# Attention-weighted message product in the second layer's segment-sum loop, moved between engines

A Trainium2 kernel in raw Bass, reviewed for correctness before it was run.

## The reference

~~~python
import numpy as np
import jax
import jax.numpy as jnp
def _softmax(x, axis=-1):
    return jax.nn.softmax(x, axis=axis)
def _gelu(x):
    return jax.nn.gelu(x, approximate=True)
def _silu(x):
    return jax.nn.silu(x)
def _sigmoid(x):
    return jax.nn.sigmoid(x)
def _layernorm(x, axis=-1, eps=1e-05):
    m = jnp.mean(x, axis=axis, keepdims=True)
    v = jnp.var(x, axis=axis, keepdims=True)
    return (x - m) / jnp.sqrt(v + eps)
def _scatter_add(tgt, idx, src, axis=0):
    return tgt.at[idx].add(src)
def _segment_sum(src, seg, n):
    return jax.ops.segment_sum(src, seg, n)
kernel_name = 'mk_gnn_resnorm_d4_gnn_r16_85355c'
def setup_inputs(seed: int=0):
    np.random.seed(seed)
    _w = jnp.asarray
    def _rec_inputs():
        import jax
        import jax.numpy as jnp
        _gk = jax.random.key(seed)
        x = -0.0005121 + 1.001 * jax.random.normal(jax.random.fold_in(_gk, 1), (3125, 64), jnp.float32)
        _s = jax.random.randint(jax.random.fold_in(_gk, 2), (50000,), 0, 3125, jnp.int32)
        _d = jax.random.randint(jax.random.fold_in(_gk, 3), (50000,), 0, 3125, jnp.int32)
        _loop = jnp.arange(3125, dtype=jnp.int32)
        src = jnp.concatenate([_s, _d, _loop])
        dst = jnp.concatenate([_d, _s, _loop])
        _o = jnp.argsort(dst, stable=True)
        src = src[_o]
        dst = dst[_o]
        edge_attr_16 = 0.000196303 + 1.00016 * jax.random.normal(jax.random.fold_in(_gk, 11), (103125, 16), jnp.float32)
        edge_attr_64 = 1.36993e-05 + 0.999972 * jax.random.normal(jax.random.fold_in(_gk, 12), (103125, 64), jnp.float32)
        edge_attr_9 = 0.000739051 + 0.999958 * jax.random.normal(jax.random.fold_in(_gk, 13), (103125, 9), jnp.float32)
        return (x, src, dst, edge_attr_16, edge_attr_64, edge_attr_9)
    x, src, dst, edge_attr_16, edge_attr_64, edge_attr_9 = _rec_inputs()
    def _L0_gnn_setup():
        import jax, jax.numpy as jnp
        import numpy as np
        N = 3125
        E = 50000
        IN_NF = 64
        HID = 128
        OUT_NF = 64
        L = 4
        EH = HID // 2
        C = 1.0
        def _w(k, shape):
            return jax.random.normal(k, shape, dtype=jnp.float32) / np.sqrt(shape[-2]).astype(np.float32)
        key = jax.random.key(seed)
        ks = jax.random.split(key, 10)
        h = jax.random.normal(ks[0], (N, IN_NF), dtype=jnp.float32)
        edges = jax.random.randint(ks[1], (2, E), 0, N, dtype=jnp.int32)
        return {'h': h, 'edges': edges, 'W_in': _w(ks[2], (IN_NF, HID)), 'b_in': jnp.zeros((HID,), jnp.float32), 'eW1': _w(ks[3], (L, 2 * HID, EH)), 'eb1': jnp.zeros((L, EH), jnp.float32), 'eW2': _w(ks[4], (L, EH, EH)), 'eb2': jnp.zeros((L, EH), jnp.float32), 'nW1': _w(ks[5], (L, HID + EH, HID)), 'nb1': jnp.zeros((L, HID), jnp.float32), 'nW2': _w(ks[6], (L, HID, HID)), 'nb2': jnp.zeros((L, HID), jnp.float32), 'W_out': _w(ks[7], (HID, OUT_NF)), 'b_out': jnp.zeros((OUT_NF,), jnp.float32)}
    _L0_gnn_all = _L0_gnn_setup()
    _L0_gnn_in = {k: v for k, v in _L0_gnn_all.items() if k in ('W_in', 'b_in', 'eW1', 'eb1', 'eW2', 'eb2', 'nW1', 'nb1', 'nW2', 'nb2', 'W_out', 'b_out')}
    del _L0_gnn_all
    def _L1_gnn_setup():
        import jax, jax.numpy as jnp
        import numpy as np
        N, E = (625, 20000)
        D, S, HE = (64, 9, 64)
        H, DQK, DV = (8, 16, 16)
        OK, OV = (H * DQK, H * DV)
        EPS_BN = 1e-05
        def tensor_product(x_e, sh, w, C):
            acc = sh[:, 0:1] * (x_e @ C[:, 0, :])
            for s in range(1, S):
                acc = acc + sh[:, s:s + 1] * (x_e @ C[:, s, :])
            return acc * w
        def mlp2(x, w1, b1, w2, b2):
            return jax.nn.relu(x @ w1 + b1) @ w2 + b2
        key = jax.random.key(seed)
        ks = jax.random.split(key, 20)
        g = lambda k, shape, fan: jax.random.normal(k, shape, jnp.float32) / np.float32(np.sqrt(fan))
        return {'tfn_features': jax.random.normal(ks[0], (N, D), jnp.float32), 'edge_features': jax.random.normal(ks[1], (E, HE), jnp.float32), 'edge_sh': jax.random.normal(ks[2], (E, S), jnp.float32), 'Wq': g(ks[3], (D, OK), D), 'Cqk': g(ks[4], (D, S, OK), D * S), 'Cv': g(ks[5], (D, S, OV), D * S), 'k_w1': g(ks[6], (HE, HE), HE), 'k_b1': jnp.zeros((HE,), jnp.float32), 'k_w2': g(ks[7], (HE, OK), HE), 'k_b2': jnp.zeros((OK,), jnp.float32), 'v_w1': g(ks[8], (HE, HE), HE), 'v_b1': jnp.zeros((HE,), jnp.float32), 'v_w2': g(ks[9], (HE, OV), HE), 'v_b2': jnp.zeros((OV,), jnp.float32), 'W_out': g(ks[10], (OV, D), OV), 'W_self': g(ks[11], (D, D), D), 'gamma': jnp.ones((D,), jnp.float32), 'beta': jnp.zeros((D,), jnp.float32), 'edge_index': jax.random.randint(ks[12], (2, E), 0, N, dtype=jnp.int32)}
    _L1_gnn_all = _L1_gnn_setup()
    _L1_gnn_in = {k: v for k, v in _L1_gnn_all.items() if k in ('Wq', 'Cqk', 'Cv', 'k_w1', 'k_b1', 'k_w2', 'k_b2', 'v_w1', 'v_b1', 'v_w2', 'v_b2', 'W_out', 'W_self', 'gamma', 'beta')}
    del _L1_gnn_all
    def _L2_gnn_setup():
        import jax, jax.numpy as jnp
        import numpy as np
        N_NODES = 6250
        N_EDGES = 100000
        HIDDEN = 64
        EDGE_DIM = 16
        key = jax.random.key(seed)
        ks = jax.random.split(key, 9)
        x = jax.random.normal(ks[0], (N_NODES, HIDDEN), dtype=jnp.float32)
        edge_index = jax.random.randint(ks[1], (2, N_EDGES), 0, N_NODES, dtype=jnp.int32)
        edge_attr = jax.random.normal(ks[2], (N_EDGES, EDGE_DIM), dtype=jnp.float32)
        s1 = 1.0 / np.sqrt(HIDDEN * 2 + EDGE_DIM)
        s2 = 1.0 / np.sqrt(HIDDEN)
        s3 = 1.0 / np.sqrt(HIDDEN * 2)
        W1 = jax.random.uniform(ks[3], (HIDDEN * 2 + EDGE_DIM, HIDDEN), jnp.float32, -s1, s1)
        b1 = jax.random.uniform(ks[4], (HIDDEN,), jnp.float32, -s1, s1)
        W2 = jax.random.uniform(ks[5], (HIDDEN, HIDDEN), jnp.float32, -s2, s2)
        b2 = jax.random.uniform(ks[6], (HIDDEN,), jnp.float32, -s2, s2)
        W3 = jax.random.uniform(ks[7], (HIDDEN * 2, HIDDEN), jnp.float32, -s3, s3)
        b3 = jax.random.uniform(ks[8], (HIDDEN,), jnp.float32, -s3, s3)
        return {'x': x, 'edge_index': edge_index, 'edge_attr': edge_attr, 'W1': W1, 'b1': b1, 'W2': W2, 'b2': b2, 'W3': W3, 'b3': b3}
    _L2_gnn_all = _L2_gnn_setup()
    _L2_gnn_in = {k: v for k, v in _L2_gnn_all.items() if k in ('W1', 'b1', 'W2', 'b2', 'W3', 'b3')}
    del _L2_gnn_all
    def _L3_gnn_setup():
        import jax, jax.numpy as jnp
        import numpy as np
        N_NODES = 6250
        N_EDGES = 100000
        D_FEAT = 64
        key = jax.random.key(seed)
        k1, k2 = jax.random.split(key)
        x = jax.random.normal(k1, (N_NODES, D_FEAT), dtype=jnp.float32)
        edge_index = jax.random.randint(k2, (2, N_EDGES), 0, N_NODES, dtype=jnp.int64)
        return {'x': x, 'edge_index': edge_index}
    _L3_gnn_all = _L3_gnn_setup()
    _L3_gnn_in = {k: v for k, v in _L3_gnn_all.items() if k in ()}
    del _L3_gnn_all
    return {'x': x, 'src': src, 'dst': dst, 'edge_attr_16': edge_attr_16, 'edge_attr_64': edge_attr_64, 'edge_attr_9': edge_attr_9, 'L0_gnn_W_in': _L0_gnn_in['W_in'], 'L0_gnn_b_in': _L0_gnn_in['b_in'], 'L0_gnn_eW1': _L0_gnn_in['eW1'], 'L0_gnn_eb1': _L0_gnn_in['eb1'], 'L0_gnn_eW2': _L0_gnn_in['eW2'], 'L0_gnn_eb2': _L0_gnn_in['eb2'], 'L0_gnn_nW1': _L0_gnn_in['nW1'], 'L0_gnn_nb1': _L0_gnn_in['nb1'], 'L0_gnn_nW2': _L0_gnn_in['nW2'], 'L0_gnn_nb2': _L0_gnn_in['nb2'], 'L0_gnn_W_out': _L0_gnn_in['W_out'], 'L0_gnn_b_out': _L0_gnn_in['b_out'], 'L1_gnn_Wq': _L1_gnn_in['Wq'], 'L1_gnn_Cqk': _L1_gnn_in['Cqk'], 'L1_gnn_Cv': _L1_gnn_in['Cv'], 'L1_gnn_k_w1': _L1_gnn_in['k_w1'], 'L1_gnn_k_b1': _L1_gnn_in['k_b1'], 'L1_gnn_k_w2': _L1_gnn_in['k_w2'], 'L1_gnn_k_b2': _L1_gnn_in['k_b2'], 'L1_gnn_v_w1': _L1_gnn_in['v_w1'], 'L1_gnn_v_b1': _L1_gnn_in['v_b1'], 'L1_gnn_v_w2': _L1_gnn_in['v_w2'], 'L1_gnn_v_b2': _L1_gnn_in['v_b2'], 'L1_gnn_W_out': _L1_gnn_in['W_out'], 'L1_gnn_W_self': _L1_gnn_in['W_self'], 'L1_gnn_gamma': _L1_gnn_in['gamma'], 'L1_gnn_beta': _L1_gnn_in['beta'], 'L2_gnn_W1': _L2_gnn_in['W1'], 'L2_gnn_b1': _L2_gnn_in['b1'], 'L2_gnn_W2': _L2_gnn_in['W2'], 'L2_gnn_b2': _L2_gnn_in['b2'], 'L2_gnn_W3': _L2_gnn_in['W3'], 'L2_gnn_b3': _L2_gnn_in['b3']}
def reference(x, src, dst, edge_attr_16, edge_attr_64, edge_attr_9, L0_gnn_W_in, L0_gnn_b_in, L0_gnn_eW1, L0_gnn_eb1, L0_gnn_eW2, L0_gnn_eb2, L0_gnn_nW1, L0_gnn_nb1, L0_gnn_nW2, L0_gnn_nb2, L0_gnn_W_out, L0_gnn_b_out, L1_gnn_Wq, L1_gnn_Cqk, L1_gnn_Cv, L1_gnn_k_w1, L1_gnn_k_b1, L1_gnn_k_w2, L1_gnn_k_b2, L1_gnn_v_w1, L1_gnn_v_b1, L1_gnn_v_w2, L1_gnn_v_b2, L1_gnn_W_out, L1_gnn_W_self, L1_gnn_gamma, L1_gnn_beta, L2_gnn_W1, L2_gnn_b1, L2_gnn_W2, L2_gnn_b2, L2_gnn_W3, L2_gnn_b3):
    import jax
    import jax.numpy as jnp
    def _L0_gnn_ref(h, edges, W_in, b_in, eW1, eb1, eW2, eb2, nW1, nb1, nW2, nb2, W_out, b_out):
        import jax, jax.numpy as jnp
        import numpy as np
        N = 3125
        E = 50000
        IN_NF = 64
        HID = 128
        OUT_NF = 64
        L = 4
        EH = HID // 2
        C = 1.0
        def _w(k, shape):
            return jax.random.normal(k, shape, dtype=jnp.float32) / np.sqrt(shape[-2]).astype(np.float32)
        row, col = (edges[0], edges[1])
        h = h @ W_in + b_in
        def layer(hc, p):
            w1, b1, w2, b2, m1, c1, m2, c2 = p
            m = jnp.concatenate([hc[row], hc[col]], axis=1)
            m = jax.nn.silu(m @ w1 + b1)
            m = jax.nn.silu(m @ w2 + b2)
            agg = jax.ops.segment_sum(m, row, num_segments=N) * C
            z = jnp.concatenate([hc, agg], axis=1)
            z = jax.nn.silu(z @ m1 + c1)
            z = z @ m2 + c2
            return (hc + z, None)
        h, _ = jax.lax.scan(layer, h, (eW1, eb1, eW2, eb2, nW1, nb1, nW2, nb2))
        return h @ W_out + b_out
    def _L1_gnn_ref(tfn_features, edge_features, edge_sh, Wq, Cqk, Cv, k_w1, k_b1, k_w2, k_b2, v_w1, v_b1, v_w2, v_b2, W_out, W_self, gamma, beta, edge_index):
        import jax, jax.numpy as jnp
        import numpy as np
        N, E = (625, 20000)
        D, S, HE = (64, 9, 64)
        H, DQK, DV = (8, 16, 16)
        OK, OV = (H * DQK, H * DV)
        EPS_BN = 1e-05
        def tensor_product(x_e, sh, w, C):
            acc = sh[:, 0:1] * (x_e @ C[:, 0, :])
            for s in range(1, S):
                acc = acc + sh[:, s:s + 1] * (x_e @ C[:, s, :])
            return acc * w
        def mlp2(x, w1, b1, w2, b2):
            return jax.nn.relu(x @ w1 + b1) @ w2 + b2
        edge_dst, edge_src = (edge_index[0], edge_index[1])
        n = tfn_features.shape[0]
        q = (tfn_features @ Wq).reshape(n, H, DQK)
        x_dst = tfn_features[edge_dst]
        wk = mlp2(edge_features, k_w1, k_b1, k_w2, k_b2)
        wv = mlp2(edge_features, v_w1, v_b1, v_w2, v_b2)
        k = tensor_product(x_dst, edge_sh, wk, Cqk).reshape(-1, H, DQK)
        v = tensor_product(x_dst, edge_sh, wv, Cv).reshape(-1, H, DV)
        attn = jnp.einsum('ehd,ehd->eh', q[edge_src], k)
        amax = jax.ops.segment_max(attn, edge_src, num_segments=n)
        ex = jnp.exp(attn - amax[edge_src])
        denom = jax.ops.segment_sum(ex, edge_src, num_segments=n)
        alpha = ex / (denom[edge_src] + 1e-16)
        upd = jax.ops.segment_sum(v * alpha[..., None], edge_src, num_segments=n)
        upd = upd.reshape(n, OV) @ W_out
        out = tfn_features @ W_self + upd
        mu = out.mean(axis=0)
        var = out.var(axis=0)
        return (out - mu) * jax.lax.rsqrt(var + EPS_BN) * gamma + beta
    def _L2_gnn_ref(x, edge_index, edge_attr, W1, b1, W2, b2, W3, b3):
        import jax, jax.numpy as jnp
        import numpy as np
        N_NODES = 6250
        N_EDGES = 100000
        HIDDEN = 64
        EDGE_DIM = 16
        src, dst = (edge_index[0], edge_index[1])
        m_in = jnp.concatenate([x[src], x[dst], edge_attr], axis=-1)
        h = jax.nn.silu(m_in @ W1 + b1)
        messages = jax.nn.silu(h @ W2 + b2)
        agg = jax.ops.segment_sum(messages, dst, num_segments=x.shape[0])
        node_in = jnp.concatenate([x, agg], axis=-1)
        return jax.nn.silu(node_in @ W3 + b3)
    def _L3_gnn_ref(x, edge_index):
        import jax, jax.numpy as jnp
        import numpy as np
        N_NODES = 6250
        N_EDGES = 100000
        D_FEAT = 64
        from_, to_ = (edge_index[0], edge_index[1])
        n = x.shape[0]
        deg = jax.ops.segment_sum(jnp.ones_like(to_, dtype=x.dtype), to_, num_segments=n)
        deg_inv = jnp.where(deg > 0, 1.0 / jnp.sqrt(deg), 0.0)
        norm = deg_inv[from_] * deg_inv[to_]
        m_j = norm[:, None] * x[from_]
        out = jax.ops.segment_sum(m_j, to_, num_segments=n)
        return out
    edge_index = jnp.stack([src, dst])
    x = _layernorm(x + _L0_gnn_ref(x, edge_index, L0_gnn_W_in, L0_gnn_b_in, L0_gnn_eW1, L0_gnn_eb1, L0_gnn_eW2, L0_gnn_eb2, L0_gnn_nW1, L0_gnn_nb1, L0_gnn_nW2, L0_gnn_nb2, L0_gnn_W_out, L0_gnn_b_out), axis=-1)
    x = _layernorm(x + _L1_gnn_ref(x, edge_attr_64, edge_attr_9, L1_gnn_Wq, L1_gnn_Cqk, L1_gnn_Cv, L1_gnn_k_w1, L1_gnn_k_b1, L1_gnn_k_w2, L1_gnn_k_b2, L1_gnn_v_w1, L1_gnn_v_b1, L1_gnn_v_w2, L1_gnn_v_b2, L1_gnn_W_out, L1_gnn_W_self, L1_gnn_gamma, L1_gnn_beta, edge_index), axis=-1)
    x = _layernorm(x + _L2_gnn_ref(x, edge_index, edge_attr_16, L2_gnn_W1, L2_gnn_b1, L2_gnn_W2, L2_gnn_b2, L2_gnn_W3, L2_gnn_b3), axis=-1)
    x = _layernorm(x + _L3_gnn_ref(x, edge_index), axis=-1)
    return x
_drawn_inputs = setup_inputs
def setup_inputs(seed=0):
    import zlib
    import numpy as np
    out = dict(_drawn_inputs(seed))
    spreads = {'L0_gnn_b_in': (0.0, 0.1),
     'L0_gnn_eb1': (0.0, 0.1),
     'L0_gnn_eb2': (0.0, 0.1),
     'L0_gnn_nb1': (0.0, 0.499),
     'L0_gnn_nb2': (0.0, 0.368),
     'L0_gnn_b_out': (0.0, 0.8),
     'L1_gnn_k_b1': (0.0, 0.1),
     'L1_gnn_k_b2': (0.0, 0.1),
     'L1_gnn_v_b1': (0.0, 0.1),
     'L1_gnn_v_b2': (0.0, 0.1),
     'L1_gnn_gamma': (1.0, 0.2),
     'L1_gnn_beta': (0.0, 0.1)}
    factors = {}
    for name, (base, spread) in spreads.items():
        noise = np.random.default_rng([zlib.crc32(name.encode()), seed]).standard_normal(out[name].shape)
        drawn = base * np.exp(spread * noise) if base else spread * noise
        out[name] = jnp.asarray(drawn.astype(out[name].dtype))
    for name, factor in factors.items():
        out[name] = (out[name] * factor).astype(out[name].dtype)
    return out
~~~

## The kernel before

This version passed the check below.

Parts that the change does not touch are left out, as marked.

~~~python
from contextlib import ExitStack
import concourse.bass as bass
from concourse import mybir
ALU = mybir.AluOpType
ACT = mybir.ActivationFunctionType
AX = mybir.AxisListType
F32 = mybir.dt.float32
BF16 = mybir.dt.bfloat16
I32 = mybir.dt.int32
P = 128
N = 3125
NE = 103125
NB = -(-N // P)
NPAD = NB * P
W = 8
EC = -(-NE // P)
ETAIL = NE - (P - 1) * EC
SC = 13
WHOLE = ((0, P - 16), (P - 16, P - 1))
FC = 62
assert EC % SC == 0 and EC % FC == 0
def groups(per):
    return -(-((NE + NB * (per * P - 1)) // (per * P)) * per // W) * W // per
GT = 4
GE = GT * P
PER = {"s": 1, "d": 1}
TILES = {o: groups(PER[o]) * PER[o] for o in "sd"}
G = TILES["d"] // GT
D = 64
HID = 128
LAYERS = 4
AHEAD = 4
CH = 5
CHN = CH * P
HALF = CHN // 2
NCH = NB // CH
BIG = 1.0e30
NOKEY = 255
A, S = 16, 9
H, HD = 8, 16
OKV = 2 * H * HD
F_OTHER, F_KEY, F_SH, F_ATTR = 0, 1, 2, 2 + S
F_NODE = F_ATTR + A
FD = F_NODE + 1
WD = OKV + FD
CHUNK = -(-TILES["d"] // (2 * (LAYERS - 1) * GT)) * GT
KC = (S - 1) * D // P
XW = D + OKV
assert KC * P == (S - 1) * D
SQ = 4
DQ = P // SQ
assert D == 2 * DQ and KC * SQ == 2 * (S - 1)
AW = H * (HD + 1) + 1
EC8 = -(-EC // W) * W
KQ = 16
MQ = TILES["d"] // KQ
LQ = MQ * P
assert MQ * KQ == TILES["d"] and KQ * H == P
class Signal:
    def __init__(self, nc, ctx, name):
        self.sem = ctx.enter_context(nc.semaphore("s_" + name))
# ... lines 62 to 65 left out
class Turn:
# ... lines 67 to 74 left out
    def buf(self, s, n=2):
        return (self.j - s) % n
    def uses(self, s, n=2):
        return (self.t - s) // n + 1 if self.fixed else self.t * (self.u // n) + (self.j - s) // n + 1
def turns(eng, n, depth, lead, body, unroll=2):
    total = n + depth
    lead = -(-lead // unroll) * unroll
# ... lines 82 to 92 left out
def build(nc, x_in, src_in, dst_in, ea16, ea64, ea9, L0_W_in, L0_b_in, L0_eW1, L0_eb1, L0_eW2, L0_eb2, L0_nW1,
# ... lines 94 to 96 left out
    with ExitStack() as ctx:
# ... lines 98 to 102 left out
        def sb(name, shape, dt=F32):
            return ctx.enter_context(nc.sbuf_tensor(name, shape, dt))
        def dram(name, shape, dt=F32):
            return nc.dram_tensor(name, shape, dt, kind="Internal").ap()
        PS = ctx.enter_context(nc.psum_tensor("psum", [P, 8 * 512], F32))
# ... lines 108 to 198 left out
        def tmp(name, shape, dt=F32):
            return pre.enter_context(nc.sbuf_tensor(name, shape, dt))
        NG = EC // FC
# ... lines 202 to 231 left out
        EW = 4
# ... lines 233 to 242 left out
        def ts(name, shape, dt=F32):
            return sorting.enter_context(nc.sbuf_tensor(name, shape, dt))
# ... lines 245 to 353 left out
        def rows_of_dve(o, at):
            n = TILES[o]
            GC = -(-n // (PER[o] * P))
# ... lines 357 to 382 left out
        def ends_sp(at):
# ... lines 384 to 386 left out
            for b in range(0, NB, CH):
# ... lines 388 to 390 left out
                for t_ in last:
                    filled_d.at(sp.dma_start(wide_rows[:, bass.ds(t_, 1), :], pattern[:].unsqueeze(1)), 16)
        records_s_dve()
        count_dve(src)
# ... lines 395 to 413 left out
        def digits_of(k, s_):
            i, j = k.i(s_), k.buf(s_)
            dve.tensor_tensor(oh_hi[j][:], iota_ps[:, 0:NB].unsqueeze(1).broadcast_to([P, W, NB]),
                              hi8[:, bass.ds(i * W, W)].unsqueeze(2).broadcast_to([P, W, NB]), ALU.is_equal)
            dve.tensor_tensor(oh_lo[j][:], iota_ps.unsqueeze(1).broadcast_to([P, W, P]),
                              lo8[:, bass.ds(i * W, W)].unsqueeze(2).broadcast_to([P, W, P]), ALU.is_equal).then_inc(digits.sem, 1)
        def columns_dve():
            step(dve.tensor_scalar(low_d[:], dst[:], P - 1, None, ALU.bitwise_and))
# ... lines 422 to 455 left out
        def totals_dve():
            def turn(k):
                if k.live(0):
                    if k.has(0, 2):
                        dve.wait_ge(counted.sem, counted.n + k.i(0) - 1)
                    digits_of(k, 0)
            turns(dve, NT8, 1, 3, turn)
        def totals_pe():
            pe.wait_ge(done.sem, done.n)
            pe.nop(nofuse=True)
            cleared.at(pe.matmul(bank[3][:, 0:NB], oh_lo[0][:, 0, :], oh_lo[0][:, 0, 0:NB], start=True, stop=True, skip_group_check=True))
            def turn(k):
                if k.live(0):
# ... lines 469 to 473 left out
                    ins.then_inc(counted.sem, 1)
            turns(pe, NT8, 1, 3, turn)
        def base_dve():
            dve.wait_ge(counted.sem, counted.n)
            step(dve.tensor_copy(cnt[:], bank[3][:, 0:NB]))
        def first_dve():
            dve.wait_ge(gb_rows.sem, gb_rows.n)
            GC = -(-TILES["d"] // (PER["d"] * P))
            step(dve.tensor_copy(blk["d"][:], PS[0:1, 6 * 512:6 * 512 + GC * P]))
            step(dve.tensor_scalar(snap[1][:, W * NB:(W + 1) * NB], first[:], 1.0, None, ALU.add))
        def places_sp():
            def turn(k):
                if k.live(0):
# ... lines 487 to 494 left out
                    sp.dma_start(node_bc[j][:], noderow[bass.ds(i * (W * P), W * P)].partition_broadcast(P)).then_inc(node_in[j].sem, 16)
            turns(sp, NT8, 2, 5, turn)
        def places_pe():
            pe.wait_ge(done.sem, done.n)
            def turn(k):
# ... lines 500 to 509 left out
                if k.live(1):
# ... lines 511 to 514 left out
                    pe.nop(nofuse=True)
                    pe.matmul(bank[4][:, 0:(W + 1) * NB], ident[:], snap[1 - j][:, W * NB:(W + 1) * NB].unsqueeze(1).broadcast_to([P, W + 1, NB]),
                              start=True, stop=True, skip_group_check=True)
                    for t in range(W):
                        ins = pe.matmul(bank[4][:, (t + 1) * NB:(W + 1) * NB], oh_lo[j][:, t, :],
                                        oh_hi[j][:, t, :].unsqueeze(1).broadcast_to([P, W - t, NB]), start=False, stop=True, skip_group_check=True)
                    ins.then_inc(prefixed.sem, 1)
            turns(pe, NT8, 2, 5, turn)
        def places_act():
            def turn(k):
                if k.live(1):
# ... lines 526 to 529 left out
                    act.copy(snap[j][:], bank[4][:, 0:(W + 1) * NB]).then_inc(snapped.sem, 1)
            turns(act, NT8, 2, 5, turn)
        def places_dve():
            def turn(k):
# ... lines 534 to 548 left out
                if k.live(1):
                    i, j = k.i(1), k.buf(1)
                    dve.wait_ge(lo_in[j].sem, lo_in[j].n + k.uses(1) * 16)
                    if k.has(1, 1):
                        dve.wait_ge(gathered.sem, gathered.n + i)
# ... lines 554 to 557 left out
                    dve.wait_ge(column_set.sem, column_set.n + i + 1)
                    dve.wait_ge(node_in[j].sem, node_in[j].n + k.uses(1) * 16)
                    for t in range(W):
                        ins = dve.scalar_tensor_tensor(tied[:, t, :], node_bc[j][:, t * P:(t + 1) * P], nodec[:, t:t + 1], earlier,
                                                       ALU.is_equal, ALU.mult, accum_out=ties[j][:, t:t + 1])
                    ins.then_inc(tie_set.sem, 1)
            turns(dve, NT8, 2, 5, turn)
        cleared, picked, tie_set, column_set = sig("part_added"), sig("silu2"), sig("second"), sig("pre_turned")
        columns_dve()
# ... lines 567 to 625 left out
        def layernorm(t):
            mean = stat[:].unsqueeze(2).broadcast_to([P, NB, D])
            inv = stat2[:].unsqueeze(2).broadcast_to([P, NB, D])
            step(dve.tensor_reduce(stat[:], t[:], AX.X, ALU.add))
            step(dve.tensor_scalar(stat[:], stat[:], 1.0 / D, None, ALU.mult))
# ... lines 631 to 672 left out
        def node_products(of, wide):
# ... lines 674 to 678 left out
            def products_dve():
                for i in range(NCH):
                    dve.wait_ge(product.sem, product.n + i + 1)
                    dve.tensor_tensor(
                        ptab[:, i * CH * D:(i + 1) * CH * D].rearrange("p (b f) -> p b f", f=D), out_of(i)[:, :, 0, :],
                        b1[:].unsqueeze(1).broadcast_to([P, CH, D]), ALU.add).then_inc(p_kept.sem, 1)
            def products_pe():
                for i in range(NCH):
# ... lines 687 to 845 left out
        def factor_pe():
            pe.wait_ge(done.sem, biases_split)
            pe.wait_ge(weights_in.sem, weights_in.n)
            def turn(k):
                if k.t == keys_at:
                    keys_pe("s", table_kept)
                if k.live(5):
# ... lines 853 to 857 left out
                    for h in range(2):
                        pe.matmul(bank[lo + h][:, :], onesb[:], kvb2[:].unsqueeze(1).broadcast_to([3, 2, OKV]), start=True, stop=True)
                    for t in range(EW):
                        ins = pe.matmul(PS[:, lo * 512 + t * OKV:lo * 512 + (t + 1) * OKV], ehid[j][:, t * P:(t + 1) * P], kvw2[:],
# ... lines 862 to 869 left out
                if k.live(3):
# ... lines 871 to 877 left out
                    ins.then_inc(e_turned.sem, 1)
            turns(pe, nf, 5, nf + 5, turn, AHEAD)
        def factor_act():
            act.wait_ge(weights_in.sem, weights_in.n)
            act.wait_ge(row_set.sem, row_set.n)
            act.nop(nofuse=True)
            def turn(k):
# ... lines 885 to 910 left out
                if k.live(3):
# ... lines 912 to 915 left out
                    act.copy(einT[j][:], bank[0][0:D, 0:EW * P]).then_inc(e_turnT.sem, 1)
            turns(act, nf, 5, nf + 5, turn, AHEAD)
        keys_at, records_at = 40, 44
        scatter_s_pool()
# ... lines 920 to 950 left out
        def net_buffers(of):
            stack = ctx.enter_context(ExitStack())
            def nb(name, shape, dt=F32):
                return stack.enter_context(nc.sbuf_tensor(f"{name}_{of}", shape, dt))
# ... lines 955 to 959 left out
        chunk = [chunks.enter_context(nc.sbuf_tensor(f"chunk{j}", [P, CHUNK, FD], F32)) for j in range(2)]
        turnedc = [chunks.enter_context(nc.sbuf_tensor(f"turnedc{j}", [GT * FD, CHUNK // GT * P], F32)) for j in range(2)]
        qst_b = chunks.enter_context(nc.sbuf_tensor("qst_b", [P, CH, D], F32))
        def edge_messages(o, local, feature=None, opening={}):
# ... lines 964 to 972 left out
            def messages_sp():
                def turn(k):
                    if k.live(0):
# ... lines 976 to 982 left out
                        if feature:
# ... lines 984 to 986 left out
                            sp.dma_start(fe[j][:], slot_rows[:, bass.ds(i * (W * FD), W * FD)]).then_inc(feat_in[j].sem, 16)
                turns(sp, n, depth, lead, turn, AHEAD)
            def messages_pool():
                def turn(k):
                    if k.live(0):
# ... lines 992 to 996 left out
                        for c_ in range(W):
                            pool.indirect_dma_start(gx[j][:, c_, :], None, xr, bass.IndirectOffsetOnAxis(ap=gi[j][:, c_:c_ + 1], axis=0)).then_inc(rows_in[j].sem, 16)
                turns(pool, n, depth, lead, turn, AHEAD)
            def messages_pe():
                def turn(k):
# ... lines 1002 to 1010 left out
                    if feature and k.live(3):
                        i, j = k.i(3), k.buf(3)
                        pe.wait_ge(feat_in[j].sem, feat_in[j].n + k.uses(3) * 16)
                        if k.has(3, 1):
                            pe.wait_ge(fe_kept.sem, fe_kept.n + i)
# ... lines 1016 to 1028 left out
                    if k.live(4):
# ... lines 1030 to 1033 left out
                        pe.nop(nofuse=True)
                        pe.matmul(bank[2][:, :], onesb[:], b2[:].unsqueeze(1).broadcast_to([3, W, D]), start=True, stop=True)
                        for q in range(GT):
                            ins = pe.matmul(bank[2][:, q * P:(q + 1) * P], h1[:, q * P:(q + 1) * P], w2[:], start=False, stop=True,
                                            skip_group_check=True)
                        ins.then_inc(second.sem, 1)
                    if k.live(5):
# ... lines 1041 to 1049 left out
                        ins.then_inc(summed.sem, 1)
                turns(pe, n, depth, lead, turn, AHEAD)
            def messages_act():
                def turn(k):
# ... lines 1054 to 1067 left out
                    if k.live(4):
# ... lines 1069 to 1072 left out
                        act.activation(msg[j][:], bank[2][:, :], ACT.Silu).then_inc(silu2.sem, 1)
                turns(act, n, depth, lead, turn, AHEAD)
            def messages_dve():
                def turn(k):
                    if k.live(0):
                        i, j = k.i(0), k.buf(0, AHEAD)
                        if k.has(0, AHEAD):
                            dve.wait_ge(rows_in[j].sem, rows_in[j].n + (k.uses(0, AHEAD) - 1) * (16 * W))
                        dve.tensor_copy(gi[j][:], gidx[o][:, bass.ds(i * W, W)]).then_inc(gi_set.sem, 1)
                    if k.live(3):
                        i, j = k.i(3), k.buf(3)
                        dve.wait_ge(keys_in[j].sem, keys_in[j].n + k.uses(3) * 16)
                        if k.has(3, 1):
                            dve.wait_ge(local_done.sem, local_done.n + i)
                        dve.tensor_scalar(oht[:], kr[j][:], lane[:, 0:1], None, ALU.is_equal).then_inc(oht_set.sem, 1)
                    if k.live(5):
# ... lines 1089 to 1091 left out
                        dve.tensor_tensor(
                            ohs[j][:], node_iota[:].unsqueeze(1).broadcast_to([P, W, P]),
                            key[o][:, bass.ds(i * W, W)].unsqueeze(2).broadcast_to([P, W, P]), ALU.is_equal).then_inc(oh_set.sem, 1)
                    if k.live(6):
                        i, j = k.i(6), k.buf(6)
# ... lines 1097 to 1108 left out
                    if k.live(3):
                        i, j, r = k.i(3), k.buf(3), k.buf(3, AHEAD)
                        dve.wait_ge(local_done.sem, local_done.n + i + 1)
                        dve.wait_ge(rows_in[r].sem, rows_in[r].n + k.uses(3, AHEAD) * (16 * W))
                        if k.has(3, 2):
                            dve.wait_ge(pre_turned.sem, pre_turned.n + i - 1)
                        dve.tensor_tensor(pre_s[j][:], bank[0][:, :], gx[r][:, :, :].rearrange("p t f -> p (t f)"), ALU.add).then_inc(pre_done.sem, 1)
                turns(dve, n, depth, lead, turn, AHEAD)
            part_added = sig("part_added")
            sum_banks = ((5, 6), (3, 7))
# ... lines 1119 to 1178 left out
        def node_stage(l, last):
# ... lines 1180 to 1251 left out
            def stage_dve():
# ... lines 1253 to 1260 left out
                def keep(i):
                    dve.wait_ge(formed.sem, formed.n + i + 1)
                    dve.tensor_tensor(ptab[:, i * CH * D:(i + 1) * CH * D].rearrange("p (b f) -> p b f", f=D), next_ps[:, :, 0, :],
                                      b1[:].unsqueeze(1).broadcast_to([P, CH, D]), ALU.add).then_inc(p_kept.sem, 1)
                def add(i):
                    dve.wait_ge(formed.sem, formed.n + i + 1)
                    s_ = xn[:, i * CH:(i + 1) * CH, :]
                    dve.tensor_tensor(s_, s_, out_ps, ALU.add).then_inc(summed_up.sem, 1)
                    dve.wait_ge(summed_up.sem, summed_up.n + i + 1)
                    step(dve.tensor_tensor(s_, s_, b_out[:].unsqueeze(1).broadcast_to([P, CH, D]), ALU.add))
                for i in range(NCH):
                    h(i)
# ... lines 1273 to 1371 left out
        def t1(name, shape, dt=F32):
            return ctx1.enter_context(nc.sbuf_tensor(name, shape, dt))
        wq = t1("wq", [D, H * HD])
        cw = t1("cw", [P, KC + 1, OKV])
        wo1 = t1("wo1", [P, D])
        wself = t1("wself", [D, D])
        gamma, beta = qst[:, 0, :], qst[:, 1, :]
        qtab = hT
        attall = t1("attall", [P, TILES["d"] * H])
        no_node = t1("no_node", [1, 1])
        xcc = ptab[0:D, 0:CHN]
# ... lines 1383 to 1433 left out
        yst = [lasts.enter_context(nc.sbuf_tensor(f"yst{j}", [P, 2, OKV], F32)) for j in range(2)]
        NY = -(-NB // 2)
# ... lines 1436 to 1491 left out
        def t2(name, shape, dt=F32):
            return loop1.enter_context(nc.sbuf_tensor(name, shape, dt))
# ... lines 1494 to 1501 left out
        kv = [t2(f"kv{j}", [P, GT, OKV]) for j in range(2)]
        qk = t2("qk", [P, GT, H * HD])
        att = [t2(f"att{j}", [P, GT * H]) for j in range(2)]
        join()
        names1 = (["gi1_set", "turned1", "xT_set", "xa_set", "sh_set", "gx_read", "q_here", "oht1_set", "qk_set", "att_set", "att_kept"]
                  + [f"{x}{p}" for x in ("main", "sum", "kv") for p in range(GT // 2)])
        s1 = {x: sig(x) for x in names1}
        keys_in1 = [sig(f"keys_in{j}") for j in range(2)]
        rows_in1 = [sig(f"rows_in{j}") for j in range(AHEAD)]
# ... lines 1511 to 1514 left out
        def upto(eng, name, k, s, lag=0):
            if k.has(s, lag):
                eng.wait_ge(s1[name].sem, s1[name].n + k.i(s) + (1 - lag))
        def logits_sp():
            def turn(k):
                if k.live(0):
# ... lines 1521 to 1526 left out
                    for s_ in range(S - 1):
                        sp.dma_start(shb[j][s_ % SQ * DQ:(s_ % SQ + 1) * DQ, s_ // SQ, :],
                                     shT[s_:s_ + 1, bass.ds(i * GE, GE)].rearrange("a n -> (a n)").partition_broadcast(DQ)).then_inc(feat_in1[j].sem, 16)
            turns(sp, G, depth1, lead1, turn, AHEAD)
        def logits_pool():
            def turn(k):
                if k.live(0):
# ... lines 1534 to 1538 left out
                    for t in range(GT):
                        pool.indirect_dma_start(gx2[r][:, t, :], None, xr2, bass.IndirectOffsetOnAxis(ap=gi1[j][:, t:t + 1], axis=0)).then_inc(rows_in1[r].sem, 16)
            turns(pool, G, depth1, lead1, turn, AHEAD)
        def logits_pe():
            def main_x(k, t):
                if k.live(3):
# ... lines 1545 to 1551 left out
                    if t % 2:
                        ins.then_inc(s1[f"main{p}"].sem, 1)
            def turn(k):
                main_x(k, 0)
# ... lines 1556 to 1558 left out
                if k.live(3):
# ... lines 1560 to 1563 left out
                    for t in range(GT):
                        ins = pe.matmul(bank[4][:, t * P:(t + 1) * P], oht1[j][:, t * P:(t + 1) * P], qtab[:, bass.ds(bl[t] * P, P)], start=True, stop=True)
                    ins.then_inc(s1["q_here"].sem, 1)
                if k.live(1):
                    i, j, r = k.i(1), k.buf(1), k.buf(1, AHEAD)
                    pe.wait_ge(rows_in1[r].sem, rows_in1[r].n + k.uses(1, AHEAD) * (16 * GT))
                    upto(pe, "xT_set", k, 1, 1)
                    pe.nop(nofuse=True)
                    for t in range(GT):
                        ins = pe.transpose(bank[0][0:D, t * P:(t + 1) * P], gx2[r][:, t, 0:D], ident[:])
                    ins.then_inc(s1["turned1"].sem, 1)
                main_x(k, 2)
                main_x(k, 3)
            turns(pe, G, depth1, lead1, turn, AHEAD)
        def logits_act():
            def turn(k):
                if k.live(4):
# ... lines 1581 to 1583 left out
                    act.nop(nofuse=True)
                    act.dma_start(vtab[:, bass.ds(i * (GT * H * HD), GT * H * HD)].rearrange("p (t f) -> p t f", f=H * HD),
                                  kv[j][:, :, H * HD:OKV]).then_inc(v_out[j].sem, 16)
                if k.live(2):
                    i, j = k.i(2), k.buf(2)
# ... lines 1589 to 1592 left out
                if k.live(4):
                    i, j = k.i(4), k.buf(4)
                    upto(act, "att_set", k, 4)
                    act.nop(nofuse=True)
                    act.copy(attall[:, bass.ds(i * (GT * H), GT * H)], att[j][:]).then_inc(s1["att_kept"].sem, 1)
                if k.live(1):
                    i, j = k.i(1), k.buf(1)
                    upto(act, "turned1", k, 1)
                    upto(act, "xa_set", k, 1, 2)
                    for h in range(2):
                        for q in range(SQ):
                            ins = act.copy(xT2[j][q * DQ:(q + 1) * DQ, h, :], bank[0][h * DQ:(h + 1) * DQ, :])
                    ins.then_inc(s1["xT_set"].sem, 1)
            turns(act, G, depth1, lead1, turn, AHEAD)
        def logits_dve():
            def factors(k, p, s):
                if k.live(s):
                    j, r = k.buf(s), k.buf(s, AHEAD)
                    upto(dve, f"main{p}", k, s)
                    for t in (2 * p, 2 * p + 1):
                        y = gx2[r][:, t, D:XW]
                        ins = dve.scalar_tensor_tensor(y, y, sh_last[j][:, t:t + 1], bank[2 + p][:, t % 2 * OKV:(t % 2 + 1) * OKV], ALU.mult, ALU.add)
                    ins.then_inc(s1[f"sum{p}"].sem, 1)
                    dve.wait_ge(wrows_in[j].sem, wrows_in[j].n + k.uses(s) * 16)
                    if k.has(s, 2):
                        dve.wait_ge(v_out[j].sem, v_out[j].n + (k.uses(s) - 1) * 16)
                    upto(dve, f"sum{p}", k, s)
                    dve.tensor_tensor(kv[j][:, 2 * p:2 * p + 2, :], gx2[r][:, 2 * p:2 * p + 2, D:XW], wkv[j][:, 2 * p:2 * p + 2, 0:OKV], ALU.mult).then_inc(s1[f"kv{p}"].sem, 1)
                    if p:
                        dve.wait_ge(s1["kv1"].sem, s1["kv1"].n + k.i(s) + 1)
                        dve.nop(nofuse=True).then_inc(s1["gx_read"].sem, 1)
            def outer_x(k, c):
                if k.live(2):
                    j = k.buf(2)
                    if c == 0:
                        upto(dve, "xT_set", k, 2)
                        dve.wait_ge(feat_in1[j].sem, feat_in1[j].n + k.uses(2) * (16 * (S - 1)))
                        upto(dve, "main1", k, 2, 2)
                    ins = dve.tensor_tensor(xa[j][:, c, :], xT2[j][:, c % 2, :], shb[j][:, c // 2, :], ALU.mult)
                    if c == KC - 1:
                        ins.then_inc(s1["xa_set"].sem, 1)
            def turn(k):
                if k.live(0):
                    i, j = k.i(0), k.buf(0)
                    if k.has(0, 2):
                        r = k.buf(2, AHEAD)
                        dve.wait_ge(rows_in1[r].sem, rows_in1[r].n + k.uses(2, AHEAD) * (16 * GT))
                    dve.tensor_copy(gi1[j][:], gidx["d"][:, bass.ds(i * GT, GT)]).then_inc(s1["gi1_set"].sem, 1)
                factors(k, 1, 4)
                if k.live(4):
# ... lines 1643 to 1646 left out
                    upto(dve, "att_set", k, 4, 1)
                    dve.tensor_tensor(qk[:], kv[j][:, :, 0:H * HD], bank[4][:, :].rearrange("p (t f) -> p t f", t=GT), ALU.mult).then_inc(s1["qk_set"].sem, 1)
                    upto(dve, "qk_set", k, 4)
                    upto(dve, "att_kept", k, 4, 2)
                    dve.tensor_reduce(att[j][:], qk[:].rearrange("p t (h d) -> p (t h) d", d=HD), AX.X, ALU.add).then_inc(s1["att_set"].sem, 1)
                if k.live(2):
                    j = k.buf(2)
                    dve.wait_ge(keys_in1[j].sem, keys_in1[j].n + k.uses(2) * 16)
                    upto(dve, "q_here", k, 2, 2)
                    dve.tensor_scalar(oht1[j], kr[j][:, 0:GE], lane[:, 0:1], None, ALU.is_equal).then_inc(s1["oht1_set"].sem, 1)
                if k.live(3):
                    i, j = k.i(3), k.buf(3)
                    dve.tensor_copy(sh_last[j][:], last_sh[:, bass.ds(i * GT, GT)]).then_inc(s1["sh_set"].sem, 1)
                    upto(dve, "sh_set", k, 3)
                outer_x(k, 0)
# ... lines 1662 to 1664 left out
                outer_x(k, 3)
            turns(dve, G, depth1, lead1, turn, AHEAD)
        logits_sp()
        weights2_sp()
# ... lines 1669 to 1672 left out
        for x in names1:
            s1[x].n += G
        for j in range(AHEAD):
            rows_in1[j].n += 16 * GT * (G // AHEAD)
# ... lines 1677 to 1686 left out
        def t4(name, shape, dt=F32):
            return loop3.enter_context(nc.sbuf_tensor(name, shape, dt))
# ... lines 1689 to 1697 left out
        carry_there, back_turned, less_set, ex_set = sig("totals"), sig("gb"), sig("less"), sig("exp")
        by_tile = attall[:].rearrange("p (k m h) -> p m h k", k=KQ, m=MQ)
        def nodes_sp():
            for h in range(H):
# ... lines 1702 to 1770 left out
        def exp_act():
            act.wait_ge(less_set.sem, less_set.n + MQ // 4)
            for c in range(4):
                part_ = attall[:, c * TILES["d"] * H // 4:(c + 1) * TILES["d"] * H // 4]
                act.activation(part_, part_, ACT.Exp).then_inc(ex_set.sem, 1)
        nodes_sp()
# ... lines 1777 to 1804 left out
        def t3(name, shape, dt=F32):
            return loop2.enter_context(nc.sbuf_tensor(name, shape, dt))
        v_in = [t3(f"v_in{j}", [P, W, H * HD]) for j in range(AHEAD)]
        msg1 = [t3(f"amsg{j}", [P, W, AW]) for j in range(2)]
        ohs2 = [oh, t3("oh_c", [P, W, P])]
        for j in range(2):
            dve.memset(msg1[j][:], 1.0)
        join()
        G2 = TILES["d"] // W
        names2 = ["oh1_set", "msg_set", "exs", "summed1"]
        s1 = {x: sig(x) for x in names2}
        acc_set = sig("part_added")
        v_here = [sig(f"v_here{j}") for j in range(AHEAD)]
        depth2, lead2 = 3, 8
        def psum_of(j, t):
            b = 1 + 3 * j + t // 3
            return PS[:, b * 512 + t % 3 * AW:b * 512 + (t % 3 + 1) * AW]
        def sums_sp():
            def turn(k):
                if k.live(0):
                    i, r = k.i(0), k.buf(0, AHEAD)
                    upto(sp, "msg_set", k, 0, AHEAD)
                    sp.nop(nofuse=True)
                    sp.dma_start(v_in[r][:].rearrange("p t f -> p (t f)"), vtab[:, bass.ds(i * (W * H * HD), W * H * HD)]).then_inc(v_here[r].sem, 16)
            turns(sp, G2, depth2, lead2, turn, AHEAD)
        def sums_pe():
            def turn(k):
                if k.live(2):
                    i, j = k.i(2), k.buf(2)
                    upto(pe, "oh1_set", k, 2)
                    upto(pe, "msg_set", k, 2)
                    upto(pe, "exs", k, 2)
                    if k.has(2, 2):
                        pe.wait_ge(acc_set.sem, acc_set.n + (i - 1) * W)
                    pe.nop(nofuse=True)
                    for t in range(W):
                        ins = pe.matmul(psum_of(j, t), ohs2[j][:, t, :], msg1[j][:, t, :], start=True, stop=True)
                    ins.then_inc(s1["summed1"].sem, 1)
            turns(pe, G2, depth2, lead2, turn, AHEAD)
        def sums_act():
            def turn(k):
                if k.live(1):
                    i, j = k.i(1), k.buf(1)
                    upto(act, "summed1", k, 1, 2)
                    act.nop(nofuse=True)
                    act.copy(msg1[j][:, :, 0:H * (HD + 1)].rearrange("p t (h d) -> p t h d", h=H)[:, :, :, HD],
                             attall[:, bass.ds(i * (W * H), W * H)].rearrange("p (t h) -> p t h", h=H)).then_inc(s1["exs"].sem, 1)
            turns(act, G2, depth2, lead2, turn, AHEAD)
        def sums_dve():
            def turn(k):
                if k.live(1):
                    i, j, r = k.i(1), k.buf(1), k.buf(1, AHEAD)
                    upto(dve, "summed1", k, 1, 2)
                    dve.tensor_tensor(
                        ohs2[j][:], node_iota[:].unsqueeze(1).broadcast_to([P, W, P]),
                        key["d"][:, bass.ds(i * W, W)].unsqueeze(2).broadcast_to([P, W, P]), ALU.is_equal).then_inc(s1["oh1_set"].sem, 1)
                    dve.wait_ge(v_here[r].sem, v_here[r].n + k.uses(1, AHEAD) * 16)
                    dve.tensor_tensor(
                        msg1[j][:, :, 0:H * (HD + 1)].rearrange("p t (h d) -> p t h d", h=H)[:, :, :, 0:HD],
                        v_in[r][:].rearrange("p t (h d) -> p t h d", h=H),
                        attall[:, bass.ds(i * (W * H), W * H)].rearrange("p (t h) -> p t h", h=H).unsqueeze(3).broadcast_to([P, W, H, HD]),
                        ALU.mult).then_inc(s1["msg_set"].sem, 1)
                if k.live(3):
                    i, j = k.i(3), k.buf(3)
                    upto(dve, "summed1", k, 3)
                    dve.nop(nofuse=True)
                    for t, b in enumerate(blocks_of(dve, "d", i)):
                        a = (acc, acc_odd)[t % 2][:, bass.ds(b * AW, AW)]
                        if t >= 2 or k.has(3, 1):
                            dve.wait_ge(acc_set.sem, acc_set.n + i * W + t - 1)
                            dve.nop(nofuse=True)
                        dve.tensor_tensor(a, a, psum_of(j, t), ALU.add).then_inc(acc_set.sem, 1)
            turns(dve, G2, depth2, lead2, turn, AHEAD)
        sums_sp()
        sums_pe()
        sums_act()
        sums_dve()
        for x in names2:
            s1[x].n += G2
        acc_set.n += G2 * W
        for j in range(AHEAD):
            v_here[j].n += 16 * len(range(j, G2, AHEAD))
        join()
        loop2.close()
        att_o = t1("att_o", [P, NB, D])
        den = t1("den", [P, CH * H])
        upd, updT = hcur, z1T
        av = acc[:].rearrange("p (b w) -> p b w", w=AW)
        upd_set = sig("upd_set")
        def update1_dve():
            step(dve.tensor_tensor(acc[:], acc[:], acc_odd[:], ALU.add))
            dve.tensor_copy(deg[:], av[:, :, AW - 1])
            for i in range(NCH):
                a4 = av[:, i * CH:(i + 1) * CH, 0:AW - 1].rearrange("p b (h d) -> p b h d", h=H)
                step(dve.tensor_scalar(den[:].rearrange("p (b h) -> p b h", h=H), a4[:, :, :, HD], 1e-16, None, ALU.add))
                step(dve.reciprocal(den[:], den[:]))
                if i:
                    dve.wait_ge(turned.sem, turned.n + i)
                for b in range(CH):
                    ins = dve.tensor_tensor(
                        upd[:, b * P:(b + 1) * P].rearrange("p (h d) -> p h d", h=H), a4[:, b, :, 0:HD],
                        den[:, b * H:(b + 1) * H].unsqueeze(2).broadcast_to([P, H, HD]), ALU.mult)
                ins.then_inc(upd_set.sem, 1)
                if i:
                    dve.wait_ge(product.sem, product.n + i)
                dve.tensor_copy(xcc[:], xT[:, i * CHN:(i + 1) * CHN]).then_inc(copied.sem, 1)
                dve.wait_ge(product.sem, product.n + i + 1)
                step(dve.tensor_copy(att_o[:, i * CH:(i + 1) * CH, :], bank[2][:, 0:CH * D].rearrange("p (b f) -> p b f", f=D)))
        def update1_pe():
            for i in range(NCH):
                pe.wait_ge(upd_set.sem, upd_set.n + i + 1)
                if i:
                    pe.wait_ge(evicted.sem, evicted.n + i)
                pe.nop(nofuse=True)
                for b in range(CH):
                    ins = pe.transpose(PS[:, b * P:(b + 1) * P], upd[:, b * P:(b + 1) * P], ident[:])
                ins.then_inc(turned.sem, 1)
                pe.wait_ge(evicted.sem, evicted.n + i + 1)
                pe.wait_ge(copied.sem, copied.n + i + 1)
                pe.nop(nofuse=True)
                for b in range(CH):
                    o = bank[2][:, b * D:(b + 1) * D]
# ... lines 1927 to 1950 left out
        step(dve.tensor_scalar(mu[:], bank[0][:, 0:D], 1.0 / N, None, ALU.mult))
        step(dve.tensor_tensor(att_o[:], att_o[:], mu[:].unsqueeze(1).broadcast_to(across), ALU.subtract))
        step(dve.tensor_scalar(att_o[:, NB - 1, :], att_o[:, NB - 1, :], real[:, 0:1], None, ALU.mult))
        step(dve.tensor_tensor(sq[:], att_o[:], att_o[:], ALU.mult))
# ... lines 1955 to 1963 left out
        step(dve.tensor_tensor(part[:], part[:], gamma[:], ALU.mult))
        step(dve.tensor_tensor(att_o[:], att_o[:], part[:].unsqueeze(1).broadcast_to(across), ALU.mult))
        step(dve.tensor_tensor(att_o[:], att_o[:], beta[:].unsqueeze(1).broadcast_to(across), ALU.add))
        step(dve.tensor_tensor(xn[:], xn[:], att_o[:], ALU.add))
        layernorm(xn)
# ... lines 1969 to 2002 left out
        def update2_dve():
            def bias(i):
                dve.wait_ge(product.sem, product.n + i + 1)
                dve.tensor_tensor(qs[i % 2][:], bank[i % 2][:, 0:CH * D].rearrange("p (b f) -> p b f", f=D),
                                  b3[:].unsqueeze(1).broadcast_to([P, CH, D]), ALU.add).then_inc(biased.sem, 1)
            def add(i):
                dve.wait_ge(silu_done.sem, silu_done.n + i + 1)
# ... lines 2010 to 2035 left out
        cv3 = conv[:].rearrange("p (b f) -> p b f", f=D)
        dinv_b = dinv[:].unsqueeze(2).broadcast_to([P, NB, D])
        step(dve.tensor_tensor(sq[:], xn[:], dinv_b, ALU.mult))
        sp.wait_ge(done.sem, done.n)
# ... lines 2040 to 2049 left out
        def conv_pool():
            def turn(k):
                if k.live(0):
# ... lines 2053 to 2057 left out
                    for c_ in range(W):
                        pool.indirect_dma_start(gx[j][:, c_, :], None, xr, bass.IndirectOffsetOnAxis(ap=gi[j][:, c_:c_ + 1], axis=0)).then_inc(rows_in3[j].sem, 16)
            turns(pool, n3, 4, 6, turn, AHEAD)
        def conv_pe():
            def turn(k):
                if k.live(3):
                    i, j, b = k.i(3), k.buf(3, AHEAD), k.buf(3)
                    pe.wait_ge(oh_set.sem, oh_set.n + i + 1)
                    pe.wait_ge(rows_in3[j].sem, rows_in3[j].n + k.uses(3, AHEAD) * (16 * W))
                    if k.has(3, 2):
                        pe.wait_ge(added.sem, added.n + i - 1)
# ... lines 2069 to 2071 left out
                    ins.then_inc(summed.sem, 1)
            turns(pe, n3, 4, 6, turn, AHEAD)
        def conv_dve():
            def turn(k):
                if k.live(0):
                    i, j = k.i(0), k.buf(0, AHEAD)
                    if k.has(0, AHEAD):
                        dve.wait_ge(rows_in3[j].sem, rows_in3[j].n + (k.uses(0, AHEAD) - 1) * (16 * W))
                    dve.tensor_copy(gi[j][:], gidx["d"][:, bass.ds(i * W, W)]).then_inc(gi_set.sem, 1)
                if k.live(3):
# ... lines 2082 to 2084 left out
                    dve.tensor_tensor(
                        ohs[b][:], node_iota[:].unsqueeze(1).broadcast_to([P, W, P]),
                        key["d"][:, bass.ds(i * W, W)].unsqueeze(2).broadcast_to([P, W, P]), ALU.is_equal).then_inc(oh_set.sem, 1)
                if k.live(4):
                    i, j = k.i(4), k.buf(4)
# ... lines 2090 to 2100 left out
                    ins.then_inc(added.sem, 1)
            turns(dve, n3, 4, 6, turn, AHEAD)
        conv_pool()
        conv_pe()
# ... lines 2105 to 2120 left out
IN = ["x", "src", "dst", "edge_attr_16", "edge_attr_64", "edge_attr_9",
# ... lines 2122 to 2126 left out
def kernel(**inputs):
# ... lines 2128 to 2132 left out
    for name in IN:
        a = np.ascontiguousarray(inputs[name])
        arrays["in_" + name] = a
        args.append(nc.dram_tensor("in_" + name, a.shape, mybir.dt.from_np(a.dtype), kind="ExternalInput").ap())
    args.append(nc.dram_tensor("out_0", (N, D), F32, kind="ExternalOutput").ap())
# ... lines 2138 to 2141 left out
~~~

## The change

In the attention layer's final summation, VectorE built the one-hot matrix, multiplied each value row by its exponentiated logit, and added the PSUM sums into the node accumulators. The change gives the multiplication to GpSimd as a new per-engine loop, `sums_pool`, so that it overlaps VectorE's one-hot and accumulation work. The buffers, the semaphores and the number of trips stay as they were. Only the engine that waits for the value rows and raises `msg_set` is different.

~~~diff
--- before.py
+++ after.py
@@ -1849,22 +1849,28 @@
                     act.nop(nofuse=True)
                     act.copy(msg1[j][:, :, 0:H * (HD + 1)].rearrange("p t (h d) -> p t h d", h=H)[:, :, :, HD],
                              attall[:, bass.ds(i * (W * H), W * H)].rearrange("p (t h) -> p t h", h=H)).then_inc(s1["exs"].sem, 1)
             turns(act, G2, depth2, lead2, turn, AHEAD)
+        def sums_pool():
+            def turn(k):
+                if k.live(1):
+                    i, j, r = k.i(1), k.buf(1), k.buf(1, AHEAD)
+                    upto(pool, "summed1", k, 1, 2)
+                    pool.wait_ge(v_here[r].sem, v_here[r].n + k.uses(1, AHEAD) * 16)
+                    pool.tensor_tensor(
+                        msg1[j][:, :, 0:H * (HD + 1)].rearrange("p t (h d) -> p t h d", h=H)[:, :, :, 0:HD],
+                        v_in[r][:].rearrange("p t (h d) -> p t h d", h=H),
+                        attall[:, bass.ds(i * (W * H), W * H)].rearrange("p (t h) -> p t h", h=H).unsqueeze(3).broadcast_to([P, W, H, HD]),
+                        ALU.mult).then_inc(s1["msg_set"].sem, 1)
+            turns(pool, G2, depth2, lead2, turn, AHEAD)
         def sums_dve():
             def turn(k):
                 if k.live(1):
-                    i, j, r = k.i(1), k.buf(1), k.buf(1, AHEAD)
+                    i, j = k.i(1), k.buf(1)
                     upto(dve, "summed1", k, 1, 2)
                     dve.tensor_tensor(
                         ohs2[j][:], node_iota[:].unsqueeze(1).broadcast_to([P, W, P]),
                         key["d"][:, bass.ds(i * W, W)].unsqueeze(2).broadcast_to([P, W, P]), ALU.is_equal).then_inc(s1["oh1_set"].sem, 1)
-                    dve.wait_ge(v_here[r].sem, v_here[r].n + k.uses(1, AHEAD) * 16)
-                    dve.tensor_tensor(
-                        msg1[j][:, :, 0:H * (HD + 1)].rearrange("p t (h d) -> p t h d", h=H)[:, :, :, 0:HD],
-                        v_in[r][:].rearrange("p t (h d) -> p t h d", h=H),
-                        attall[:, bass.ds(i * (W * H), W * H)].rearrange("p (t h) -> p t h", h=H).unsqueeze(3).broadcast_to([P, W, H, HD]),
-                        ALU.mult).then_inc(s1["msg_set"].sem, 1)
                 if k.live(3):
                     i, j = k.i(3), k.buf(3)
                     upto(dve, "summed1", k, 3)
                     dve.nop(nofuse=True)
@@ -1877,8 +1883,9 @@
             turns(dve, G2, depth2, lead2, turn, AHEAD)
         sums_sp()
         sums_pe()
         sums_act()
+        sums_pool()
         sums_dve()
         for x in names2:
             s1[x].n += G2
         acc_set.n += G2 * W
~~~

## The check

The check is the build for the chip, then a run in the instruction-level simulator with its race detector on. The run must end, and the outputs must be finite and agree with the reference within bounds. The ways it can end:

A. it passes
B. a data race: two accesses to the same memory (SBUF, PSUM or DRAM) that nothing orders, a PSUM bank conflict among them
C. a semaphore race: a wait that different increments can meet, or an increment or clear that is not ordered with a wait and can change what the wait sees
D. deadlock or hang: instructions wait on each other for ever, whether the build finds the cycle, the simulator stops, or the run times out
E. NaN or inf turns up in an output or on the way
F. wrong values: finite, but they differ from the reference by more than the check allows
G. a read of memory that was never written or still holds another tile's data, or an access out of bounds
H. the build refuses the kernel: no space, an operand or instruction that the hardware rules do not allow, or a check of the builder such as low-precision accumulation
I. the chip stops the program with an error

## The review, before the run

**Trip counts.** `TILES["d"]` is floor((103125 + 25·127)/128) = 830, rounded up to 832, so `G2` is 104. `sums_pool` runs `turns(pool, G2, depth2, lead2, turn, AHEAD)` with the same arguments as the other four loops and acts on `k.live(1)`. `msg_set` therefore gets 104 increments, matching `s1[x].n += G2`. Each `v_here[r]` gets 26 DMAs of 16, matching the unchanged bookkeeping. `uses(1, AHEAD)` is the expression VectorE used.

**`v_in[r]`, four slots.** SP writes slot r for trip i after `upto(sp, "msg_set", k, 0, AHEAD)`, that is `msg_set` ≥ i−3. Trips 0 to i−4 of the product are then complete, and i−4 was the slot's last reader. GpSimd reads after `v_here[r]` reaches 16 × uses. The next DMA on that semaphore cannot start until GpSimd has passed this wait and finished, so no two DMAs share a count.

**`msg1[j]`, two slots.** GpSimd writes columns 0..15 of each 17-wide head group, ACT writes column 16, and column 136 keeps the 1.0 from the memset. These bytes are disjoint, as they were with VectorE. Before writing, both engines wait `summed1` with lag 2, which is `summed1` ≥ i−1, so the matmuls of trip i−2 are done. PE waits `oh1_set`, `msg_set` and `exs` separately, so it never relied on VectorE raising the first two in order.

**First trips.** In trips 0 and 1 the `summed1` wait is absent. The VectorE memset of `msg1` and the `Exp` over `attall` precede `join()`, whose body is not shown. Even if that join ordered GpSimd weakly, GpSimd waits for `v_here[r]`, raised by a DMA that SP issues after the join. The memset and exponentials are ordered before it provided SP takes part in the join.

**`ohs2[j]`.** VectorE still waits `summed1` with lag 2 before overwriting it. Removing its `v_here` wait exposes nothing, since VectorE no longer reads `v_in`.

**PSUM.** `psum_of` uses banks 1 to 3 for j = 0 and 4 to 6 for j = 1, with at most 3 × 137 = 411 columns per bank. PE waits `acc_set` ≥ (i−1)·8 before reusing a set. VectorE waits `summed1` ≥ i+1 before reading. GpSimd touches no PSUM operand, which the Trainium skill's page "PSUM — Partial Sum Buffer" forbids.

**Deadlock.** GpSimd trip i needs the matmuls of i−2 and DMA i. DMA i needs GpSimd trip i−4. The matmuls of i−2 need the adds of i−4, which need the matmuls of i−4. Every edge goes to an earlier trip or stage, and GpSimd has no other work in this loop.

**GpSimd ordering.** The skill's "GPSIMD Engine Reference" says consecutive Pool instructions do not synchronise the eight cores. Each product here is partition-local. Reuse of a `msg1` slot two trips later goes through `msg_set`, PE and `summed1`. Sharing an SBUF port with VectorE costs time only.

**Exit.** The last product is followed by `msg_set`, the PE matmuls, `summed1` and VectorE's final adds. `loop2.close()` and the new `att_o` and `den` therefore cannot meet a live GpSimd read or write. The increments of `msg_set` come from one engine during this phase.

**Operands.** All operands are fp32 in SBUF from partition 0. The output has three free dimensions (137, 17 and 1 steps). The zero-step broadcast and the register offset into `attall` are the ones VectorE accepted. The multiply is the same fp32 operation, so values should not move.

**Least trusted place.** This is the `pool.tensor_tensor` instruction itself. No visible line shows GpSimd running elementwise work with a register-held offset and register-valued waits. `pool` has no `nop(nofuse=True)` before it, though VectorE had none for the same instruction. A build refusal would come from here.

Chances: A 89%, B 3%, C 1%, D 2%, E 0.5%, F 1%, G 0.5%, H 2.5%, I 0.5%.

Forecast: A.

## The result

The version passed the check. It also gave the right result on a Trainium2 chip.

## Which parts matter

Each of these was run through the same check:

- the change without its part at lines 1856 to 1856 (from `i, j, r = k.i(1), k.buf(1), k.buf(1, AHEAD)`) of the kernel before: passed the check

## Why

The change moves one reader of `v_in` and `attall` and one writer of `msg1` to another instruction stream. VectorE's waits no longer cover the product, so every order it needs must come from a wait or from `join()`. Each one traced below does.

**`v_in[r]`, four slots.** GpSimd reads after `pool.wait_ge(v_here[r].sem, v_here[r].n + k.uses(1, AHEAD) * 16)`, the wait VectorE used to make. SP refills a slot after `upto(sp, "msg_set", k, 0, AHEAD)`, which for trip i means `msg_set` ≥ i−3 above its base. The product of trip i−4, the slot's last reader, is then complete. Had the `v_here` wait stayed on VectorE alone, GpSimd could have read the slot while its DMA was in flight (not run).

**`msg1[j]`, two slots.** `upto(pool, "summed1", k, 1, 2)` makes GpSimd wait for `summed1` ≥ i−1, so the matmuls of trip i−2 have finished with the slot. A lag of 3 would have let the product overwrite rows that those matmuls still read (not run). ACT writes the seventeenth column of each head group through `[:, :, :, HD]`, and GpSimd writes `0:HD`, so the two writers touch different bytes and need no order between them.

**The matmul's inputs.** VectorE used to raise `oh1_set` before `msg_set`. Now the two come from different engines in either order. This is safe because PE waits for `oh1_set`, `msg_set` and `exs` by name before each group of eight matmuls.

**Counts.** `TILES["d"]` is 832 and `G2` is 104. The old multiply was deleted rather than duplicated, so `msg_set` still rises 104 times, as `s1[x].n += G2` records. With both copies kept, it would rise twice per trip. SP would then refill slots too early, and the recorded base would be short (not run). Without the call `sums_pool()` nothing raises `msg_set`, and PE would stay at its first `upto(pe, "msg_set", k, 2)` (not run).

**No cycle.** In trip i, GpSimd waits for DMA i and for the matmuls of trip i−2. Those matmuls wait for the adds of trip i−4, and DMA i waits for the product of trip i−4. Every edge goes back to earlier work.

**Start and end.** GpSimd's first product follows a DMA that SP issues after the `join()` that comes after the memsets. Its last product is followed by `msg_set`, the matmuls, `summed1`, VectorE's adds and another `join()` before `loop2.close()`. The body of `join` is left out, so its part in this is inferred.

**Numbers.** Each output element is still one fp32 product of the same two inputs. All operands are in SBUF, so the rule that bars GpSimd from PSUM is kept.

The run that kept the old line `i, j, r = k.i(1), k.buf(1), k.buf(1, AHEAD)` on VectorE also passed. It shows only that the unused `r` there is harmless. It does not test any wait. No run removes a wait, so which waits are strictly needed rests on reading. Whether the move saves time is not shown either.

## On a chip

The version gave the right result on a Trainium2 chip, so correctness there rests on that result and not only on the simulator. By the Trainium skill's "GPSIMD Engine Reference", the eight Pool cores are not ordered against one another between consecutive instructions; the code avoids that hazard, because each product stays inside its own partitions, and slot reuse goes through `msg_set` for `v_in` and through `msg_set`, PE and `summed1` for `msg1`. The speed of the product on GpSimd beside VectorE's two-input instructions is left open, since no timing is shown.

## The review in hindsight

The forecast of A was right. The deciding step was to take each buffer that the product touches and find the semaphore that orders it: `v_here` for the filled slot, `summed1` with lag 2 for the free one, and `msg_set` for both PE and SP. The remark that PE waits for the three producers separately closed one of the orders that the change removed, that of `oh1_set` before `msg_set`.

The review put its least trust in whether the build accepts `pool.tensor_tensor` with a register-held offset into `attall` and register-valued waits before it. The pass settles that in favour of the code. The treatment of the first trips depended on SP taking part in `join()`. The review stated that as a condition, and the pass is consistent with it. No real flaw was found.

## What to carry to other kernels

When an operation moves to another engine, list every order that it needs, and name what now gives each one: input filled, output slot free, partner writers, and the consumer's wait. Check that the old copy is gone, so that increments per trip still match the recorded base, and that the new per-engine loop is called with the same trip count. For a move to GpSimd, also check that no operand is in PSUM and that no Pool instruction reads, without a wait, partitions that another core wrote in the instruction before.
